# A change to a kernel

A Trainium2 kernel in raw Bass. Each change is traced through the code before it is run; then its result is given, and at the end why.

## The inputs

From the reference program:

~~~python
kernel_name = 'mk_gps_d1_gnn_r64_7f28a4'
~~~

The reference program's inputs, by name, type and shape:

~~~text
x: float32 [10000, 512]
src: int32 [12500]
dst: int32 [12500]
L0_gnn_W1: float32 [512, 1024]
L0_gnn_a_src1: float32 [4, 256]
L0_gnn_a_dst1: float32 [4, 256]
L0_gnn_b1: float32 [1024]
L0_gnn_W2: float32 [1024, 1024]
L0_gnn_a_src2: float32 [4, 256]
L0_gnn_a_dst2: float32 [4, 256]
L0_gnn_b2: float32 [1024]
L0_gnn_Wfc: float32 [1024, 512]
L0_gnn_bfc: float32 [512]
L0_mix_qkv_w: float32 [1536, 512]
L0_mix_qkv_b: float32 [1536]
L0_mix_out_w: float32 [512, 512]
L0_mix_out_b: float32 [512]
L0_mix_ln_gamma: float32 [512]
L0_mix_ln_beta: float32 [512]
L0_ffn_Wr: float32 [512, 8]
L0_ffn_br: float32 [8]
L0_ffn_W1: float32 [8, 512, 32]
L0_ffn_b1: float32 [8, 32]
L0_ffn_W2: float32 [8, 32, 512]
L0_ffn_b2: float32 [8, 512]
~~~

## The kernel

This version passes the check below. Parts that the changes do not touch are left out, as marked.

~~~python
import concourse.bass as bass
from concourse import mybir
from contextlib import ExitStack
f32 = mybir.dt.float32
f32r = mybir.dt.float32r
bf16 = mybir.dt.bfloat16
i32 = mybir.dt.int32
ALU = mybir.AluOpType
ACT = mybir.ActivationFunctionType
AX = mybir.AxisListType
P = 128
N = 10000
D = 512
HC = 1024
HEADS = 4
C = HC // HEADS
NT = -(-N // P)
LAST = N - (NT - 1) * P
NPAD = NT * P
HALF = 2 * C + 2 * HEADS
ALS, ALD = 2 * C, 2 * C + HEADS
ALS2, DEN = HALF + 2 * C, HALF + 2 * C + HEADS
ROW = 2 * HALF
# ... lines 24 to 27 left out
SLOTS = 64
NITEMS = -(-(NT + (EP * EK) // SLOTS + 4) // 4) * 4
IG = NITEMS // 4
# ... lines 31 to 33 left out
NE = 8
CAP = 3125
KD = D // P
KH = HC // P
GT = 4
NG = -(-NT // GT)
# ... lines 40 to 42 left out
def chunk_at(k):
    return k * P if k < 4 else HALF + (k - 4) * P
# ... lines 45 to 50 left out
        self.eng, self.sem, self.n, self.base = eng, sem, 0, 0
    def mark(self, ins):
        ins.then_inc(self.sem, 1)
        self.n += 1
    def sync(self):
        self.eng.wait_ge(self.sem, self.base + self.n)
    def link(self, ins):
        self.mark(ins)
        self.sync()
def semaphores(nc, stack, suffix=""):
    taken = []
    def clear():
        nc.clear_and_free_semaphores(taken)
        nc.all_engine_barrier()
    def sem(name):
        taken.append(nc.alloc_semaphore(name + suffix))
        return taken[-1]
    stack.callback(clear)
    return sem
# ... lines 70 to 72 left out
def build(nc, x, src, dst, W1, as1, ad1, b1, W2, as2, ad2, b2, Wfc, bfc, qkv_w, qkv_b, out_w, out_b,
          gamma, beta, Wr, br, fW1, fb1, fW2, fb2, out):
    h1t = nc.dram_tensor("h1_table", (NPAD, ROW), f32)
    h2t = nc.dram_tensor("h2_table", (NPAD, ROW), f32)
    yt = nc.dram_tensor("gnn_out", (NPAD, D), f32)
    xtt = nc.dram_tensor("x_norm_t_parts", (NPAD, 2 * D), f32)
    xst = nc.dram_tensor("x_sums", (NPAD, D), f32)
    slots = nc.dram_tensor("slot_table", (NITEMS * SLOTS, 1), i32)
    keep = ExitStack()
    with keep:
        def ksb(name, shape, dt=f32):
            return keep.enter_context(nc.sbuf_tensor(name, shape, dt))
        K = {}
        K["ident"] = ksb("ident", [P, P])
# ... lines 87 to 96 left out
        K["kv"] = ksb("kv", [P, KD, P + 1])
        K["incl"] = ksb("incl", [P, P])
        dram = dict(h1t=h1t, h2t=h2t, yt=yt, slots=slots, xtt=xtt, xst=xst)
        with ExitStack() as st:
            wq = st.enter_context(nc.sbuf_tensor("wq", [P, 2, KD, D], f32r))
            with ExitStack() as layers:
                raw1 = layers.enter_context(nc.sbuf_tensor("w_raw1", [P, KH, ROW], f32))
                raw = raw1[:, :, :].rearrange("p k r -> p (k r)")
                with ExitStack() as first:
                    sem = semaphores(nc, first)
# ... lines 107 to 117 left out
def edges(nc, K, pre, src, dst, dram):
    with ExitStack() as st:
        def sb(name, shape, dt=f32):
            return st.enter_context(nc.sbuf_tensor(name, shape, dt))
        sem = semaphores(nc, st)
# ... lines 123 to 132 left out
        on = sb("at_node", [EP, EK, P], bf16)
        upto = sb("so_far", [EP, NT, EK], bf16)
        rk = sb("rank", [EP, NT, EK])
        low = sb("earlier", [P, P], bf16)
        one = sb("ones_b", [P, P], bf16)
# ... lines 138 to 141 left out
        base = sb("tile_base", [P, NT])
# ... lines 143 to 145 left out
        row = sb("item_row", [1, NITEMS])
        first = sb("item_first", [1, NITEMS])
# ... lines 148 to 167 left out
        def _(e):
# ... lines 169 to 181 left out
        def _(e):
# ... lines 183 to 205 left out
            pc.mark(e.iota(par[:, :].rearrange("p (a b) -> p a b", b=2), pattern=[[0, NITEMS // 2], [1, 2]],
                           base=0, channel_multiplier=0, allow_small_or_imprecise_dtypes=True))
# ... lines 208 to 210 left out
        def _(e):
# ... lines 212 to 282 left out
        def _(e):
# ... lines 284 to 293 left out
        def _(e):
# ... lines 295 to 320 left out
def dense_in(nc, K, pre, wq, x, qkv_b, gamma, beta, bfc, out_b, coming, dram):
    with ExitStack() as st:
        def sb(name, shape, dt=f32):
            return st.enter_context(nc.sbuf_tensor(name, shape, dt))
        w1 = sb("w1", [P, 2, KD, ROW], f32r)
# ... lines 326 to 330 left out
def weights_in(nc, K, pre, st, w1, wkv, bkv, wq, qkv_b, gamma, beta):
    def sb(name, shape, dt=f32):
        return st.enter_context(nc.sbuf_tensor(name, shape, dt))
    sem = semaphores(nc, st)
    w1s, qs, arep = pre["w1"], pre["qkv"], pre["att"]
    raw = sb("qkv_t", [P, KD, 3 * D])
# ... lines 337 to 340 left out
    pst = [st.enter_context(nc.psum_tensor(f"ps_wt{i}", [P, D], f32)) for i in range(2)]
    psb = [st.enter_context(nc.psum_tensor(f"ps_wb{i}", [P, D], f32)) for i in range(2)]
    psq = st.enter_context(nc.psum_tensor("ps_qb", [P, KD], f32))
    small_in, turned, taken, q_hi, w_hi, pool_prod, folded, pool_lo, rep_ready, bias_mm, dv = (sem(n) for n in (
# ... lines 345 to 348 left out
    def part(b, i, k):
        return wq[:, i, k, :] if b == 0 else wkv[:, i, k, (b - 1) * D:b * D]
    @block.scalar
    def _(e):
# ... lines 353 to 364 left out
    def _(e):
# ... lines 366 to 374 left out
    def _(e):
# ... lines 376 to 391 left out
    def _(e):
# ... lines 393 to 407 left out
        for lo, hi in ((ALS, HALF), (ALS2, DEN)):
            c.mark(e.tensor_copy(w1[:, 0, :, lo:hi], w1s[:, :, lo:hi]))
        c.sync()
        for lo, hi in ((ALS, HALF), (ALS2, DEN)):
# ... lines 412 to 421 left out
def tiles_in(nc, K, st, stage, w1, wkv, bkv, x, bfc, out_b, coming, dram):
    raw, W, att_s, att_d = coming
    w_flat = raw[:, :, :].rearrange("p k r -> p (k r)")
    def sb(name, shape, dt=f32):
        return st.enter_context(nc.sbuf_tensor(name, shape, dt))
    sem = semaphores(nc, st)
    ps = lambda name, w=D: st.enter_context(nc.psum_tensor(name, [P, w], f32))
# ... lines 429 to 439 left out
    xt = sb("x_norm_t", [P, 2, 2, D], f32r)
# ... lines 441 to 443 left out
    one = sb("one_column", [P, 1])
    bias = sb("last_biases", [P, 2, D])
    idx = sb("slot_of", [EP, 2, 2], i32)
    psh0, psh1, psh2, psk, psg0, psg1, psg2, psg3 = (
        ps(n) for n in ("ps_h0", "ps_h1", "ps_h2", "ps_k", "ps_g0", "ps_g1", "ps_g2", "ps_g3"))
    psh, psg = (psh0, psh1, psh2), (psg0, psg1, psg2, psg3)
    pst = psh0
# ... lines 451 to 456 left out
    S = {n: sem(n) for n in names}
# ... lines 458 to 464 left out
    def _(e):
# ... lines 466 to 501 left out
    def _(e):
# ... lines 503 to 514 left out
    def _(e):
# ... lines 516 to 537 left out
        def body(i, it, p, ahead=True):
# ... lines 539 to 577 left out
    def _(e):
# ... lines 579 to 594 left out
        def low(i, p):
            e.wait_ge(S["hi_ready"], i + 1)
            e.tensor_tensor(xt[:, p, 1, :], pst[:, :], xt[:, p, 0, :].bitcast(f32), ALU.subtract).then_inc(S["lo_ready"], 1)
# ... lines 598 to 602 left out
        def body(i, it, p, ahead=True, folded=None):
# ... lines 604 to 606 left out
            e.tensor_copy(ho[:, p, DEN:ROW], K["den0"][:, bass.ds(i, 1)].to_broadcast([P, HEADS])).then_inc(S["den_ready"], 1)
# ... lines 608 to 624 left out
            e.tensor_tensor(kp[:, 1, :], kf[:, :], kp[:, 0, :].bitcast(f32), ALU.subtract).then_inc(S["kp_lo"], 1)
# ... lines 626 to 630 left out
        def low_rows(i, p):
            e.wait_ge(S["xp_hi"], i + 1)
            e.tensor_tensor(xp[:, p, 1, :], xn[:, :], xp[:, p, 0, :].bitcast(f32), ALU.subtract).then_inc(S["xp_lo"], 1)
# ... lines 634 to 667 left out
        c.base, c.n = 0, A_STEPS * TRIPS + A_START + 8 * KH
# ... lines 669 to 673 left out
        e.tensor_copy(K["kv"][:, :, P:P + 1], psh1[:, 0:KD].unsqueeze(2)).then_inc(S["kv_taken"], 1)
        e.wait_ge(S["kv_taken"], 1)
        for k in range(KD):
            e.scalar_tensor_tensor(K["kv"][:, k, 0:P], bkv[:, D + k * P:D + (k + 1) * P], K["kv"][:, k, P:P + 1], psk[:, k * P:(k + 1) * P],
                                   ALU.mult, ALU.add).then_inc(S["kv_taken"], 1)
        e.wait_ge(S["kv_taken"], KD + 1)
    @block.tensor
    def _(e):
# ... lines 682 to 690 left out
        def product(p, w, outs):
            for k in range(KD):
                for n, (a, b) in enumerate(((0, 0), (0, 1), (1, 0))):
                    for o, c0, c1 in outs:
                        last = e.matmul(o, xt[:, p, a, k * P:(k + 1) * P], w[:, b, k, c0:c1],
                                        start=(k == 0 and n == 0), stop=(k == KD - 1 and n == 2))
            return last
# ... lines 698 to 705 left out
        def body(i, p, ahead=True):
            e.wait_ge(S["lo_ready"], i + 2)
            e.wait_ge(S["h_taken"], i + 1)
            product(p, w1, [(o[:, 0:c1 - c0], c0, c1) for (c0, c1), o in zip(BANKS, psh)]).then_inc(S["h_done"], 1)
            e.wait_ge(S["kf_ready"], i + 1)
            product(p, wkv, ((psk[:, :], 0, D),)).then_inc(S["k_done"], 1)
# ... lines 712 to 723 left out
        gather_keys(NT, 0, LAST, final=True)
# ... lines 725 to 745 left out
def slots_in(nc, K, dram):
    with ExitStack() as st:
        def sb(name, shape, dt=f32):
            return st.enter_context(nc.sbuf_tensor(name, shape, dt))
        sem = semaphores(nc, st)
        raw = sb("slots_raw", [IG, 4, SLOTS], i32)
        si, di = sb("slots_src_i", [IG, 4, SLOTS], i32), sb("slots_dst_i", [IG, 4, SLOTS], i32)
        sf = sb("slots_f", [IG, 2, 4, 2, SLOTS])
        ps = [st.enter_context(nc.psum_tensor(f"ps_slots{i}", [2 * SLOTS, NITEMS], f32)) for i in range(2)]
        s_in, parts, turned, dv = (sem(n) for n in ("slots_loaded", "slots_parts", "slots_turned", "slots_dve"))
        block = st.enter_context(nc.Block())
        @block.sync
        def _(e):
            e.dma_start(raw[:, :, :], dram["slots"].ap().rearrange("(g i s) o -> i g (s o)", i=IG, s=SLOTS)).then_inc(s_in, 16)
        @block.vector
        def _(e):
# ... lines 762 to 771 left out
            e.wait_ge(turned, 1)
# ... lines 773 to 776 left out
        def _(e):
# ... lines 778 to 782 left out
            last.then_inc(turned, 1)
def gat_items(nc, K, st, layer, raw, wh, wl, bcol, bias, coming, table, result, sums):
    def sb(name, shape, dt=f32):
        return st.enter_context(nc.sbuf_tensor(f"{name}{layer}", shape, dt))
    sem = semaphores(nc, st, str(layer))
    def ps(name, rows=P):
        return st.enter_context(nc.psum_tensor(f"{name}{layer}", [rows, D], f32))
    first = layer == 1
# ... lines 791 to 793 left out
    state = sb("state", [P, 4, ROW])
# ... lines 795 to 818 left out
    ff = sb("features_t", [P, 2, D])
    ft = sb("features_t_parts", [P, 2, 2, HC], f32r)
    ho = sb("next_rows", [P, 2, OW])
    if not first:
        sx = sb("x_sum_rows", [P, 2, D])
        sums_in = [sem(f"sums_in{p}_") for p in range(2)]
    psb, psp, psa0, psa1, pst, psh0, psh1, psh2 = (ps(n) for n in ("ps_b", "ps_p", "ps_a0", "ps_a1", "ps_t", "ps_h0", "ps_h1", "ps_h2"))
    names = ("d_ready a_done s_taken e_ready x_ready p_ready b_done pt_ready c_done combined turned f_ready first_hi second_hi "
# ... lines 827 to 832 stand in the diff
    block = st.enter_context(nc.Block())
    def pairs(e):
        return e.value_load(K["nitems"][0:1, 0:1], min_val=1, max_val=NITEMS // 2 - 2)
    def base_of(e, i):
        return e.value_load(K["items"][0:1, bass.ds(i + NITEMS, 1)], min_val=0, max_val=3 * ROW)
    def tile_of(e, i):
        return e.value_load(K["items"][0:1, bass.ds(i, 1)], min_val=0, max_val=NT - 1)
    @block.sync
    def _(e):
        for p in range(2):
            e.sem_inc(h_out[p], 16 if first or p == 0 else 32)
        if not first:
            e.sem_inc(sums_in[1], 16)
        def load(i, p):
            t = tile_of(e, i)
            e.dma_start(state[:, p, :], tab[bass.ds(t * P, P), :]).then_inc(loaded[p], 16)
        def load_sums(i, p):
            t = tile_of(e, i)
            e.dma_start(sx[:, p, :], sums.ap()[bass.ds(t * P, P), :]).then_inc(sums_in[p], 16)
# ... lines 852 to 862 left out
        with e.Fori(0, n) as tt:
            it = e.snap(tt)
            for p in range(2):
# ... lines 866 to 879 left out
                e.dma_start(res[bass.ds(t * P, P), :], ho[:, p, :]).then_inc(h_out[p], 16)
                if not first:
                    load_sums(i + 2, p)
        for p in range(2):
            wait_apart(e, h_out[p], n * 16 + (16 if first or p == 0 else 32), S["ended"])
# ... lines 885 to 888 left out
    def _(e):
        e.sem_inc(S["second_ready"], 1)
        def index(i, p):
            e.tensor_copy(ix[:, p:p + 1], K["slot_src"][:, bass.ds(i, 1)]).then_inc(S["index_ready"], 1)
# ... lines 893 to 897 left out
        def others(i):
            wait_apart(e, S["n_ready"], i + 1, S["pool_apart"])
            e.tensor_copy(node[:, :], node_s[:, bass.ds(i, 1)]).then_inc(S["node_ready"], 1)
# ... lines 901 to 903 left out
        def second_low(i, p):
            wait_apart(e, S["second_hi"], i + 1, S["pool_apart"])
            e.tensor_tensor(ft[:, p, 1, D:HC], ff[:, 1, :], ft[:, p, 0, D:HC].bitcast(f32), ALU.subtract).then_inc(S["second_ready"], 1)
# ... lines 907 to 933 left out
    def _(e):
        e.sem_inc(S["pt_ready"], 1)
        e.sem_inc(S["f_ready"], 1)
# ... lines 937 to 947 left out
        def alphas(i):
            e.wait_ge(S["b_done"], i + 2)
            e.activation(pt[:, :], psp[:, 0:2 * P], ACT.Copy).then_inc(S["pt_ready"], 1)
        def features(i, j):
            n = i * 2 + j
# ... lines 953 to 959 stand in the diff
            e.wait_ge(S["f_ready"], i * 2 + j + 2)
            e.wait_ge(last_done, i + 1)
            e.activation(ft[:, p, 0, j * D:(j + 1) * D], ff[:, j, :], ACT.Copy).then_inc(S[("first_hi", "second_hi")[j]], 1)
        if first:
            e.dma_start(coming[0][:, :, :], coming[1].rearrange("(k p) n -> p k n", p=P)).then_inc(S["coming_in"], 16)
            e.wait_ge(S["w_whole"], 1)
        for k in range(KH):
            e.activation(wh[:, k, 0:WC], raw[:, k, 0:WC], ACT.Copy).then_inc(S["w_hi"], 1)
# ... lines 968 to 974 left out
        n = pairs(e)
        with e.Fori(0, n) as tt:
            it = e.snap(tt)
            for p in range(2):
                i = e.snap(it * 2 + p)
# ... lines 980 to 982 left out
                if first:
                    e.wait_ge(S["h0_done"], i + 1)
                    e.wait_ge(h_out[p], it * 16 + 16)
                    e.activation(ho[:, p, 0:CUT], psh0[:, 0:CUT], ACT.Copy).then_inc(S["h0_taken"], 1)
# ... lines 987 to 989 left out
                if first:
                    e.wait_ge(S["h1_done"], i + 1)
                    e.activation(ho[:, p, CUT:2 * CUT], psh1[:, 0:CUT], ACT.Copy).then_inc(S["h1_taken"], 1)
                    e.wait_ge(S["h2_done"], i + 3)
                    e.activation(ho[:, p, 2 * CUT:WEXT], psh2[:, 0:WEXT - 2 * CUT], ACT.Copy).then_inc(S["h2_taken"], 1)
# ... lines 995 to 997 left out
    def _(e):
        c = Chain(e, S["b_dve"])
        if first:
            e.tensor_copy(raw[:, :, ALS2:DEN], raw[:, :, ALS:ALD]).then_inc(S["w_whole"], 1)
# ... lines 1002 to 1005 left out
        c.mark(e.tensor_tensor(twin[:, :], K["ident"][:, 0:SLOTS], K["ident"][:, SLOTS:P], ALU.add))
# ... lines 1007 to 1013 left out
        e.tensor_scalar(absent[:, :, :], twin[:, :].unsqueeze(1).to_broadcast([P, HEADS, SLOTS]), NEG, None, ALU.mult).then_inc(S["neg_ready"], 1)
# ... lines 1015 to 1017 left out
        before = c.n
        def summed(i, it, p):
            e.wait_ge(S["h0_done"], i + 2)
# ... lines 1021 to 1023 left out
        def prepare(i, it, p):
# ... lines 1025 to 1031 left out
            e.tensor_tensor(y[:, :, :], twin[:, :].unsqueeze(1).to_broadcast([P, HEADS, SLOTS]),
                            yw[:, :].unsqueeze(2).to_broadcast([P, HEADS, SLOTS]), ALU.mult).then_inc(S["d_ready"], 1)
        def first_low(i, p):
            e.wait_ge(S["first_hi"], i + 1)
            e.tensor_tensor(ft[:, p, 1, 0:D], ff[:, 0, :], ft[:, p, 0, 0:D].bitcast(f32), ALU.subtract).then_inc(S["first_ready"], 1)
        def softmax_exponents(i, it, p, o):
# ... lines 1038 to 1042 left out
            bm, ba = (flat[:, bass.ds(o + k, HEADS)] for k in (ALS, ALD))
# ... lines 1044 to 1050 left out
            e.tensor_tensor(shift[:, 0:HEADS], new[:, ALD:HALF], z2[:, 0:HEADS], ALU.subtract).then_inc(S["e_ready"], 1)
            e.tensor_tensor(shift[:, HEADS:2 * HEADS], shift[:, HEADS:2 * HEADS], z2[:, 0:HEADS], ALU.subtract).then_inc(S["e_ready"], 1)
            e.tensor_tensor(ee[:, :], z2[:, HEADS:2 * HEADS], z2[:, 0:HEADS], ALU.subtract).then_inc(S["e_ready"], 1)
        def softmax_weights(i, p, o):
# ... lines 1055 to 1061 left out
            c.link(e.tensor_tensor(new[:, DEN:ROW], dn[:, 0, :], dn[:, 1, :], ALU.add))
            c.link(e.reciprocal(dn[:, 2, :], new[:, DEN:ROW]))
# ... lines 1064 to 1066 left out
            e.tensor_tensor(pr[:, :, :, :].rearrange("p a g s -> p g a s"), xe.rearrange("p (g a) s -> p g a s", g=2),
                            dn[:, 2, :].rearrange("p (g a) -> p g a", g=2).unsqueeze(3).to_broadcast([P, 2, 2, SLOTS]), ALU.mult)\
             .then_inc(S["p_ready"], 1)
        def combine(i, p, o):
# ... lines 1071 to 1073 left out
            for h in range(HEADS):
                a = (psa0, psa1)[h // 2][:, (h % 2) * C:(h % 2 + 1) * C]
                last = e.scalar_tensor_tensor(state[:, 2 + p, head_at(h):head_at(h) + C], flat[:, bass.ds(o + head_at(h), C)],
                                              cs[:, h:h + 1], a, ALU.mult, ALU.add)
            last.then_inc(S["combined"], 1)
        def weights_low(*ks):
            for k in ks:
                e.wait_ge(S["w_hi"], k + 1)
# ... lines 1082 to 1088 stand in the diff
        prepare(1, 0, 1)
        weights_low(4)
        softmax_exponents(1, 0, 1, base[1])
        combine(0, 0, base[0])
        weights_low(5)
# ... lines 1094 to 1117 stand in the diff
    @block.tensor
    def _(e):
        e.sem_inc(S["a_done"], 1)
        e.sem_inc(S["b_done"], 1)
        e.sem_inc(last_done, 2)
        def spread(i):
# ... lines 1124 to 1129 left out
        def turn_alpha(i):
            e.wait_ge(S["p_ready"], i + 1)
            wait_apart(e, S["pt_ready"], i + 1, S["pe_apart"])
            for j in range(2):
                last = e.transpose(psp[:, j * P:(j + 1) * P], pr[:, j, :, :].rearrange("p g s -> p (g s)"), K["ident"][:, :])
            last.then_inc(S["b_done"], 1)
        def aggregate(i, p):
            e.wait_ge(S["pt_ready"], i + 2)
            e.wait_ge(S["combined"], i + 1)
            for j in range(2):
                for g in range(2):
                    rows, cols = slice(g * SLOTS, (g + 1) * SLOTS), slice(j * C, (j + 1) * C)
                    last = e.matmul((psa0, psa1)[g][:, cols], pt[rows, j * P:(j + 1) * P], gr[rows, p, cols], start=True, stop=True)
# ... lines 1143 to 1152 stand in the diff
                for n, (a, b) in enumerate(((0, 0), (0, 1), (1, 0))):
                    last = e.matmul(out, ft[:, p, a, k * P:(k + 1) * P], (wh, wl)[b][:, k, c0:c1],
                                    start=(k == 0 and n == 0), stop=(k == KH - 1 and n == 2))
            return last
        e.wait_ge(S["neg_ready"], 3)
        spread(0)
# ... lines 1159 to 1164 left out
        n = pairs(e)
        with e.Fori(0, n) as tt:
            it = e.snap(tt)
            for p in range(2):
                i = e.snap(it * 2 + p)
                h0 = psh0 if first or p == 0 else psh1
# ... lines 1171 to 1175 left out
                early = (0, 1, 2) if first else (0, 1)
                product(out, p, early[:1], c0, c1)
                spread(i + 2)
                product(out, p, early[1:], c0, c1)
                aggregate(i + 1, 1 - p)
                product(out, p, [k for k in range(4) if k not in early], c0, c1)
                e.wait_ge(S["second_ready"], i + 2)
                if first:
                    product(out, p, (4, 5, 6, 7), c0, c1).then_inc(S["h0_done"], 1)
                    e.wait_ge(S["h1_taken"], i + 1)
                    c0, c1 = BANKS[1]
                    product(psh1[:, 0:c1 - c0], p, (0,), c0, c1)
                    turn(i + 1, 1 - p, 0)
                    product(psh1[:, 0:c1 - c0], p, (1, 2, 3, 4, 5, 6, 7), c0, c1).then_inc(S["h1_done"], 1)
                    e.wait_ge(S["h2_taken"], i + 1)
                    c0, c1 = BANKS[2]
                    product(psh2[:, 0:c1 - c0], p, (0,), c0, c1)
                    turn(i + 1, 1 - p, 1)
                    product(psh2[:, 0:c1 - c0], p, (1, 2, 3, 4, 5, 6, 7), c0, c1).then_inc(S["h2_done"], 1)
# ... lines 1195 to 1203 stand in the diff
        def sb(name, shape, dt=f32):
            return st.enter_context(nc.sbuf_tensor(name, shape, dt))
        T = dict(mw=sb("mix_out_w", [P, 2, KD, D], f32r), w1=sb("expert_w1", [P, 2, KD, 2 * P], f32r),
                 w2=sb("expert_w2", [P, 2, 2, D], f32r), wr=sb("router_w", [P, KD, 2 * NE], f32r),
# ... lines 1208 to 1218 stand in the diff
    ow = sb("out_w_rows", [P, KD, D])
    owt = sb("out_w_t", [P, KD, D])
    w1s, w2s, wrs, b2s = sb("ew1_stage", [P, KD, 2 * P]), sb("ew2_stage", [P, 2, D]), sb("wr_stage", [P, KD, NE]), sb("eb2_stage", [GROWS, D])
    b2h = sb("eb2_high", [GROWS, D], f32r)
    brs = sb("br_stage", [P, NE])
    bm = sb("head_mask", [P, P])
    sels = sb("rows_stage", [GROWS, 2 * P])
    heads = sb("heads_stage", [P, D])
    lows = sb("low_rows_stage", [P, GT * 8])
    kvm = sb("kv_masked", [P, KD, P])
# ... lines 1229 to 1237 stand in the diff
        e.dma_start(ow[:, :, :], out_w.rearrange("(b p) c -> p b c", p=P)).then_inc(ow_in, 16)
        for k in range(KD):
            e.dma_start(w1s[:, k, :].rearrange("p (e f) -> p e f", e=NE),
                        fW1[:, k * P:(k + 1) * P, :].rearrange("e p f -> p e f")).then_inc(rest_in, 16)
        e.dma_start(w2s[:, :, :], fW2.rearrange("e f d -> (e f) d").rearrange("(k p) d -> p k d", p=P)).then_inc(rest_in, 16)
# ... lines 1243 to 1264 stand in the diff
        c.mark(e.memset(T["b2"][:, :].bitcast(f32), 0.0))
        c.mark(e.memset(T["one"][:, :], 1.0))
# ... lines 1267 to 1274 stand in the diff
                                   pattern=[[-1, NE], [0, 32]], channel_multiplier=1))
        by_head = heads[:, :].rearrange("p (k g c) -> p k g c", k=KD, g=2)
        for j in range(GT):
            for r in (0, 8):
                c.link(e.affine_select(out=by_head, in_=by_head, compare_op=ALU.not_equal, fill=1.0, base=-32 * j - r,
                                       pattern=[[-2, KD], [-1, 2], [0, 64]], channel_multiplier=1))
        c.link(e.affine_select(out=lows[:, :].rearrange("p (j h) -> p j h", j=GT), in_=lows[:, :].rearrange("p (j h) -> p j h", j=GT),
                               compare_op=ALU.not_equal, fill=-1.0, base=-8, pattern=[[-32, GT], [-1, 8]], channel_multiplier=1))
# ... lines 1283 to 1344 stand in the diff
    rh, rs = sb("g_norm_high", [P, P], f32r), sb("g_norm_parts", [P, GN], f32r)
    hg = sb("g_hidden", [P, 2, GN])
    hs = sb("g_hidden_parts", [P, 2, 2, GN], f32r)
    bn = sb("g_bn", [P, 6])
    mv = sb("g_mean_var", [P, GT, 2])
    va, sd, r3, n3 = sb("g_var", [P, GT]), sb("g_sd", [P, GT]), sb("g_rs", [P, GT]), sb("g_shift", [P, GT])
    lg, pe, pr, s0, s1, tw, po, ga = (sb(n, [P, GT, NE]) for n in (
        "r_logits", "r_exp", "r_probs", "r_first", "r_second", "r_top", "r_pos", "r_gate"))
    m8 = sb("r_max8", [P, GT, NE])
    i8u = sb("r_index8", [P, GT, NE], mybir.dt.uint32)
    i8f = sb("r_index8_f", [P, GT, NE])
    sl = sb("r_chosen", [P, GT, NE], bf16)
    t4 = sb("r_small", [P, 4, GT])
    run = sb("r_running", [P, NE])
    lt = hg[0:2 * NE, 1, :]
    gh, g3 = sb("r_gate_high", [P, GT, NE], f32r), sb("r_gate_parts", [P, GT, GROWS])
    gs = sb("g_gate_t_parts", [GROWS, GN], f32r)
    rot = [st.enter_context(nc.psum_tensor(f"ps_rot{i}", [P, D], f32)) for i in range(4)]
    pst = [st.enter_context(nc.psum_tensor(f"ps_turn{i}", [P, D], f32)) for i in range(2)]
    pss = st.enter_context(nc.psum_tensor("ps_small", [P, D], f32))
    psc = st.enter_context(nc.psum_tensor("ps_counts", [P, D], f32))
    names = ("q_done q_ready qrelu_ready dve_apart chain_b chain_r m_done m_taken rs_ready "
             "n_done qn_ready qp_hi qp_lo o_done z_ready var_ready sd_ready zs_ready zn_ready zn_ready_pool z_turned zt_hi zt_lo "
# ... lines 1368 to 1374 stand in the diff
    TAKEN = dict(q="q_ready", h="h_taken", n="qn_ready", g="hg_ready", w="out_ready", o="z_ready")
    STAGE = dict(q=0, n=1, o=1, h=2, g=2, w=2)
    assert len(USES) % 4 == 0
    def bank(kind, j):
        return rot[USES.index((kind, j)) % 4]
# ... lines 1380 to 1383 left out
        before = u < 0
        k, m = USES[u % 4 + len(USES) - 4 if before else u]
        e.wait_ge(S[TAKEN[k]], (r if before else r + 1) * PER[k] + m + 1)
    FULL = NG - 1
    REST = NT - FULL * GT
    assert NG % 2 == 0
    block = st.enter_context(nc.Block())
    def first(n):
        return isinstance(n, int) and n == 0
    def rounds(e, body):
        body(0, 0, (True, False, False))
        body(1, 1, (True, True, False))
        with nc.Fori(0, NG // 2 - 1, engines=[e.engine], hint_back_edge=True) as t:
            h = e.snap(t)
            for p in range(2):
                body(e.snap(h * 2 + 2 + p), p, (True, True, True))
        body(NG, 0, (False, True, True))
        body(NG + 1, 1, (False, False, True))
    @block.sync
# ... lines 1403 to 1423 stand in the diff
        load(FULL)
        e.wait_ge(y_in, 16 * NG)
        e.wait_ge(t_in, 16 * GT * NG)
    @block.gpsimd
    def _(e):
# ... lines 1429 to 1431 left out
        def body(r, p, on):
            a, b, c = on
            u, g = r - 1, r - 2
            if b:
                for j in range(KD):
                    e.wait_ge(S["qp_hi"], u * KD + j + 1)
                    e.tensor_tensor(qp[:, 1, j, :], qf[:, j, :], qp[:, 0, j, :].bitcast(f32), ALU.subtract).then_inc(S["qp_lo"], 1)
            if c:
                for j in range(2):
                    e.wait_ge(S["hs_hi"], g * 2 + j + 1)
                    e.tensor_tensor(hs[:, 1, j, :], hg[:, j, :], hs[:, 0, j, :].bitcast(f32), ALU.subtract).then_inc(S["hs_lo"], 1)
# ... lines 1443 to 1447 left out
            if c:
                wait_apart(e, S["out_ready"], g * GT + 4 * GT, apart)
                if not (isinstance(g, int) and g == NG - 1):
                    e.dma_start(out[bass.ds(g * GN, GN), :].rearrange("(j p) d -> p j d", p=P), ob[:, :, :]).then_inc(stored, 16)
                else:
                    lo = FULL * GN
                    e.dma_start(out[lo:lo + (REST - 1) * P, :].rearrange("(j p) d -> p j d", p=P), ob[:, 0:REST - 1, :]).then_inc(stored, 16)
                    e.dma_start(out[(NT - 1) * P:N, :], ob[0:LAST, REST - 1, :]).then_inc(stored, 16)
        rounds(e, body)
        e.wait_ge(stored, 16 * (NG + 1))
    @block.scalar
    def _(e):
# ... lines 1460 to 1464 left out
        def query_hi(u, j):
# ... lines 1466 to 1468 left out
            e.activation(qp[:, 0, j, :], qf[:, j, :], ACT.Copy).then_inc(S["qp_hi"], 1)
        def query(r, j):
# ... lines 1471 to 1475 left out
            e.activation(bank("q", j)[:, :], bank("q", j)[:, :], ACT.Relu, bias=K["bq"][:, j:j + 1]).then_inc(S["qrelu_ready"], 1)
        def body(r, p, on):
# ... lines 1478 to 1490 left out
            if c:
                e.wait_ge(S["rt_done"], g + 1)
                e.wait_ge(S["hs_lo"], g * 2 + 2)
                e.activation(lt, pss[0:2 * NE, :], ACT.Copy).then_inc(S["lt_ready"], 1)
# ... lines 1495 to 1501 left out
            if c:
                for j in range(2):
                    e.wait_ge(S["h_done"], g * 2 + j + 1)
                    e.wait_ge(S["hs_lo"], g * 2 + j + 1)
                    e.activation(hg[:, j, :], bank("h", j)[:, :], ACT.Gelu, bias=T["b1"][:, j:j + 1]).then_inc(S["h_taken"], 1)
                for j in range(2):
# ... lines 1508 to 1510 left out
                    e.activation(hs[:, 0, j, :], hg[:, j, :], ACT.Copy).then_inc(S["hs_hi"], 1)
# ... lines 1512 to 1520 left out
    def _(e):
# ... lines 1522 to 1534 left out
        def turn_lo(g, j):
            e.wait_ge(S["zt_hi"], g * GT + j + 1)
            e.tensor_tensor(zt[:, 1, :, j * P:(j + 1) * P], pst[j % 2][:, :].rearrange("p (k n) -> p k n", k=KD),
                            zt[:, 0, :, j * P:(j + 1) * P].bitcast(f32), ALU.subtract).then_inc(S["zt_lo"], 1)
# ... lines 1539 to 1555 left out
                e.scalar_tensor_tensor(rs[rows, j * P:(j + 1) * P], rh[rows, :].bitcast(f32), T["part"][rows, 0:1], rn[rows, :],
                                       ALU.mult, ALU.add).then_inc(S["rs_ready"], 1)
        def summed(u, p, j):
            e.wait_ge(S["o_done"], u * GT + j + 1)
            if j == 0:
                e.wait_ge(y_in, u * 16 + 16)
# ... lines 1562 to 1567 left out
        def result(g, p, j):
            e.wait_ge(S["w_done"], g * GT + j + 1)
            if j == 0 and not first(g):
                e.wait_ge(stored, g * 16)
            e.tensor_tensor(ob[:, j, :], bank("w", j)[:, :], z[:, p, j, :], ALU.add).then_inc(S["out_ready"], 1)
        def body(r, p, on):
# ... lines 1574 to 1597 left out
            if c:
                e.wait_ge(S["gt_done"], g + 1)
                e.tensor_copy(gs[:, :], pss[0:GROWS, 0:GN]).then_inc(S["gs_ready"], 1)
# ... lines 1601 to 1622 left out
        def choose(g):
            e.wait_ge(S["r_done"], g + 1)
            both = pss[:, 0:GT * 2 * NE].rearrange("p (j w e) -> p j w e", j=GT, w=2)
            cb.link(e.tensor_tensor(lg[:, :, :], both[:, :, 0, :], T["br"][:, :, :], ALU.add))
# ... lines 1627 to 1629 left out
            e.tensor_tensor(lg[:, :, :], lg[:, :, :], wide(0), ALU.subtract).then_inc(S["lg_ready"], 1)
# ... lines 1631 to 1671 left out
    def _(e):
# ... lines 1673 to 1815 left out
def kernel(**inputs):
# ... lines 1817 to 1822 left out
    for name in _INS:
        a = _np.ascontiguousarray(inputs[name])
        arrays[f"in_{name}_dram"] = a
        args.append(nc.dram_tensor(f"in_{name}_dram", a.shape, _mybir.dt.from_np(a.dtype), kind="ExternalInput").ap())
    args.append(nc.dram_tensor("out_0_dram", (N, D), f32, kind="ExternalOutput").ap())
# ... lines 1828 to 1830 left out
~~~

## The check

Each version is built for the chip and then run in the instruction-level simulator with its race detector on. The run must end, and the outputs must be finite and agree with the reference within bounds. A version can fail by a data race, a semaphore race, a deadlock, NaN or inf, wrong values, a read of memory that it has not written, or a refusal by the build. The simulator fills memory that was never written with NaN and refuses most reads of bytes that still belong to an earlier tile. The race detector takes semaphore waits and drains, with what follows from them, as order. Queue order serves between TensorE's matmuls and transposes, except in the row-tile case below; on another engine it does not order a compute instruction's write after an earlier compute instruction's read, whatever the distance. It also counts as data races, when nothing orders them, two engines on one PSUM bank and 32-partition quadrant, reads included; two matmuls from different row tiles of one tiling mode into one bank and quadrant; and two Pool instructions in which different Q7 cores both read or both write the same 16 partitions, the cores being counted from each operand's start partition. A wait on an engine's compute instruction covers its earlier compute instructions. Most reads of SBUF or PSUM bytes last written under another tensor's name are refused, padding included.

## Change 1, to the kernel above

~~~diff
--- before.py
+++ after.py
@@ -827,6 +827,7 @@
              "first_ready second_ready h0_done h1_done h2_done h0_taken h1_taken h2_taken den_ready index_ready n_ready neg_ready node_ready b_dve ended pool_apart pe_apart w_whole w_hi w_lo b_in coming_in").split()
     S = {n: sem(n) for n in names}
     last_done = S["h2_done" if first else "h0_done"]
+    turned_in = (pst, pst if first else psh2)
     gathered, loaded, h_out = ([sem(f"{n}{p}_") for p in range(2)] for n in ("gathered", "loaded", "rows_out"))
     tab, res = table.ap(), result.ap()
     half_rows = tab.rearrange("n (a b) -> (n a) b", a=2)
@@ -953,7 +954,7 @@
             e.wait_ge(S["turned"], n + 1)
             e.wait_ge(S[("first_ready", "second_ready")[j]], i + 1)
             for b in range(4):
-                last = e.activation(ff[:, j, b * P:(b + 1) * P], pst[:, b * P:(b + 1) * P], ACT.Relu,
+                last = e.activation(ff[:, j, b * P:(b + 1) * P], turned_in[j][:, b * P:(b + 1) * P], ACT.Relu,
                                     bias=bcol[:, 4 * j + b:4 * j + b + 1])
             last.then_inc(S["f_ready"], 1)
         def high(i, p, j):
@@ -1082,7 +1083,7 @@
                 e.tensor_tensor(wl[:, k, 0:WC], raw[:, k, 0:WC], wh[:, k, 0:WC].bitcast(f32), ALU.subtract).then_inc(S["w_lo"], 1)
         weights_low(0, 1)
         prepare(0, 0, 0)
-        base = [base_of(e, i) for i in range(2)]
+        base = [base_of(e, i) for i in range(3)]
         softmax_exponents(0, 0, 0, base[0])
         weights_low(2, 3)
         softmax_weights(0, 0, base[0])
@@ -1094,24 +1095,30 @@
         softmax_weights(1, 1, base[1])
         weights_low(6, 7)
         start = c.n - before
+        carried = [e.alloc_register(f"carried_base{layer}_{k}") for k in range(2)]
+        for k in range(2):
+            e.reg_mov(carried[k], base[1 + k])
         n = pairs(e)
         with e.Fori(0, n) as tt:
             it = e.snap(tt)
             c.base, c.n = e.snap(it * start + (start + before)), 0
             for p in range(2):
                 i = e.snap(it * 2 + p)
+                base = base[1:] if p else [e.snap(r, min_val=0, max_val=3 * ROW) for r in carried]
                 first_low(i, p)
                 prepare(i + 2, it + 1, p)
-                base = [base[1] if p else base_of(e, i + 1), base_of(e, i + 2)]
                 if not first:
                     summed(i, it, 1 - p)
                 softmax_exponents(i + 2, it + 1, p, base[1])
                 combine(i + 1, 1 - p, base[0])
+                base.append(base_of(e, i + 3))
                 softmax_weights(i + 2, p, base[1])
                 if first:
                     t = tile_of(e, i)
                     e.wait_ge(h_out[p], it * 16 + 16)
                     e.tensor_copy(ho[:, p, DEN:ROW], K["den0"][:, bass.ds(t, 1)].to_broadcast([P, HEADS])).then_inc(S["den_ready"], 1)
+            for k in range(2):
+                e.reg_mov(carried[k], base[1 + k])
             assert c.n == start, (c.n, start)
         if not first:
             summed(e.snap(n * 2), n, 1)
@@ -1143,10 +1150,10 @@
             last.then_inc(S["c_done"], 1)
         def turn(i, p, j):
             e.wait_ge(S["combined"], i + 2)
-            e.wait_ge(S["f_ready"], i * 2 + j + 1)
+            e.wait_ge(S["f_ready"], i * 2 + j + 1 if first or (isinstance(i, int) and i == 0) else i * 2 + j)
             for b in range(4):
                 k = 4 * j + b
-                last = e.transpose(pst[:, b * P:(b + 1) * P], state[:, 2 + p, chunk_at(k):chunk_at(k) + P], K["ident"][:, :])
+                last = e.transpose(turned_in[j][:, b * P:(b + 1) * P], state[:, 2 + p, chunk_at(k):chunk_at(k) + P], K["ident"][:, :])
             last.then_inc(S["turned"], 1)
         def product(out, p, ks, c0, c1):
             for k in ks:
@@ -1195,9 +1202,8 @@
                 else:
                     product(h0[:, :], p, (4,), 0, D)
                     turn(i + 1, 1 - p, 0)
-                    product(h0[:, :], p, (5, 6), 0, D)
                     turn(i + 1, 1 - p, 1)
-                    product(h0[:, :], p, (7,), 0, D).then_inc(S["h0_done"], 1)
+                    product(h0[:, :], p, (5, 6, 7), 0, D).then_inc(S["h0_done"], 1)
 GROWS = 96
 def tail(nc, K, wq, out_w, Wr, br, fW1, fb1, fW2, fb2, out, dram):
     with ExitStack() as st:
@@ -1208,11 +1214,19 @@
                  b2=sb("expert_b2", [GROWS, D], f32r), ks=sb("ksum_by_head", [P, KD, 32]),
                  br=sb("router_b_rep", [P, GT, NE]), b1=sb("expert_b1_c", [P, 2]), sel=sb("expert_rows", [GROWS, 2 * P], f32r),
                  head=sb("head_rows", [P, D], f32r), part=sb("low_rows", [P, 1]),
-                 tri=sb("earlier_b", [P, P], bf16), one=sb("ones_bf", [P, P], bf16), i8=sb("iota_8", [P, NE]))
+                 tri=sb("earlier_b", [P, P], bf16), one=sb("ones_bf", [P, P], bf16), i8=sb("iota_8", [P, NE]),
+                 xt=sb("g_xn_t", [P, 2, KD, GT * P], f32r))
+        sem = semaphores(nc, st)
+        T["turned_in"] = sem("t_turned_in")
         with ExitStack() as prep:
-            tail_weights(nc, K, prep, T, out_w, Wr, br, fW1, fb1, fW2, fb2)
-        tail_groups(nc, K, st, T, wq, out, dram)
-def tail_weights(nc, K, st, T, out_w, Wr, br, fW1, fb1, fW2, fb2):
+            tail_weights(nc, K, prep, T, out_w, Wr, br, fW1, fb1, fW2, fb2, dram)
+        tail_groups(nc, K, st, sem, T, wq, out, dram)
+def load_turned(e, T, dram, g, last):
+    for j in range(GT):
+        row = (NT - 1) * P if last and j >= NT - (NG - 1) * GT else g * GT * P + j * P
+        e.dma_start(T["xt"][:, :, :, j * P:(j + 1) * P].bitcast(f32),
+                    dram["xtt"].ap()[bass.ds(row, P), :].rearrange("p (a k n) -> p a k n", a=2, k=KD)).then_inc(T["turned_in"], 16)
+def tail_weights(nc, K, st, T, out_w, Wr, br, fW1, fb1, fW2, fb2, dram):
     def sb(name, shape, dt=f32):
         return st.enter_context(nc.sbuf_tensor(name, shape, dt))
     sem = semaphores(nc, st)
@@ -1229,9 +1243,9 @@
     kvt = sb("kv_turned", [P, KD, P])
     pst = [st.enter_context(nc.psum_tensor(f"ps_owt{i}", [P, D], f32)) for i in range(2)]
     psm = [st.enter_context(nc.psum_tensor(f"ps_mw{i}", [P, D], f32)) for i in range(2)]
-    ow_in, rest_in, act_in, mask, turned, taken, kv_masked, products, p_taken, dv, pool = (sem(n) for n in (
-        "ow_loaded", "tail_loaded", "tail_small_loaded", "mask_ready", "ow_turned", "ow_taken", "kv_masked_ready", "mix_products",
-        "mix_taken", "tail_dve", "tail_pool"))
+    ow_in, rest_in, act_in, head_mask, mask, turned, taken, kv_masked, products, p_taken, w_hi, dv, pool = (sem(n) for n in (
+        "ow_loaded", "tail_loaded", "tail_small_loaded", "head_mask_ready", "mask_ready", "ow_turned", "ow_taken", "kv_masked_ready",
+        "mix_products", "mix_taken", "expert_w_high", "tail_dve", "tail_pool"))
     block = st.enter_context(nc.Block())
     @block.sync
     def _(e):
@@ -1243,22 +1257,29 @@
         e.dma_start(wrs[:, :, :], Wr.rearrange("(k p) e -> p k e", p=P)).then_inc(rest_in, 16)
         for r in (0, 32, 64):
             e.dma_start(b2s[r:r + NE, :], fb2).then_inc(rest_in, 16)
+        load_turned(e, T, dram, 0, False)
         e.wait_ge(rest_in, 144)
     @block.scalar
     def _(e):
         e.dma_start(brs[:, :], br.rearrange("(o c) -> o c", o=1).to_broadcast([P, NE])).then_inc(act_in, 16)
         e.dma_start(T["b1"][:, :], fb1.rearrange("e f -> (e f)").rearrange("(k p) -> p k", p=P), allow_slow_non_contiguous=True)\
          .then_inc(act_in, 16)
+        e.wait_ge(turned, 1)
+        e.activation(kvt[:, :, :], pst[0][:, :].rearrange("p (k d) -> p k d", k=KD), ACT.Copy).then_inc(taken, 1)
         for k in range(KD):
-            e.wait_ge(turned, k + 1)
-            e.activation(owt[:, k, :], pst[k % 2][:, :], ACT.Copy).then_inc(taken, 1)
-        e.wait_ge(turned, KD + 1)
-        e.activation(kvt[:, :, :], pst[0][:, :].rearrange("p (k d) -> p k d", k=KD), ACT.Copy).then_inc(taken, 1)
+            e.wait_ge(turned, k + 2)
+            e.activation(owt[:, k, :], pst[(k + 1) % 2][:, :], ACT.Copy).then_inc(taken, 1)
+        e.wait_ge(rest_in, 144)
+        e.activation(T["w1"][:, 0, :, :], w1s[:, :, :], ACT.Copy).then_inc(w_hi, 1)
+        e.activation(T["w2"][:, 0, :, :], w2s[:, :, :], ACT.Copy).then_inc(w_hi, 1)
         e.wait_ge(act_in, 32)
     @block.gpsimd
     def _(e):
         c = Chain(e, pool)
-        c.mark(e.memset(bm[:, :], 0.0))
+        c.link(e.memset(bm[:, :], 0.0))
+        c.link(e.memset(bm[0:64, 0:64], 1.0))
+        e.memset(bm[64:P, 64:P], 1.0).then_inc(head_mask, 1)
+        e.wait_ge(head_mask, 1)
         c.mark(e.memset(sels[:, :], 0.0))
         c.mark(e.memset(heads[:, :], 0.0))
         c.mark(e.memset(lows[:, :], 0.0))
@@ -1267,8 +1288,6 @@
         c.mark(e.iota(T["i8"][:, :], pattern=[[1, NE]], base=0, channel_multiplier=0, allow_small_or_imprecise_dtypes=True))
         c.sync()
         c.link(e.tensor_copy(T["tri"][:, :], K["incl"][:, :]))
-        c.link(e.memset(bm[0:64, 0:64], 1.0))
-        c.link(e.memset(bm[64:P, 64:P], 1.0))
         by_expert = sels[:, :].rearrange("p (n c) -> p n c", n=NE)
         for r in (0, 64):
             c.link(e.affine_select(out=by_expert, in_=by_expert, compare_op=ALU.not_equal, fill=1.0, base=-r,
@@ -1283,62 +1302,63 @@
         e.engine_nop().then_inc(mask, 1)
     @block.tensor
     def _(e):
-        e.wait_ge(ow_in, 16)
-        for k in range(KD):
-            if k >= 2:
-                e.wait_ge(taken, k - 1)
-            for j in range(4):
-                last = e.transpose(pst[k % 2][:, j * P:(j + 1) * P], ow[:, j, k * P:(k + 1) * P], K["ident"][:, :])
-            last.then_inc(turned, 1)
         e.wait_ge(kv_masked, 1)
-        e.wait_ge(taken, KD)
         for k in range(KD):
             last = e.transpose(pst[0][:, k * P:(k + 1) * P], kvm[:, k, :], K["ident"][:, :])
         last.then_inc(turned, 1)
-        e.wait_ge(taken, KD + 1)
+        e.wait_ge(ow_in, 16)
         for k in range(KD):
+            if k:
+                e.wait_ge(taken, k)
+            for j in range(4):
+                last = e.transpose(pst[(k + 1) % 2][:, j * P:(j + 1) * P], ow[:, j, k * P:(k + 1) * P], K["ident"][:, :])
+            last.then_inc(turned, 1)
+        for k in range(KD):
+            e.wait_ge(taken, k + 2)
             if k >= 2:
                 e.wait_ge(p_taken, k - 1)
             e.matmul(psm[k % 2][:, :], kvt[:, k, :], owt[:, k, :], start=True, stop=True).then_inc(products, 1)
     @block.vector
     def _(e):
         c = Chain(e, dv)
-        e.wait_ge(mask, 1)
+        e.wait_ge(head_mask, 1)
+        e.tensor_tensor(kvm[:, :, :], K["kv"][:, :, 0:P], bm[:, :].unsqueeze(1).to_broadcast([P, KD, P]), ALU.mult)\
+         .then_inc(kv_masked, 1)
         c.link(e.memset(T["ks"][:, :, :], 0.0))
         for k in range(KD):
             for r in (2 * k, 2 * k + 8):
                 c.mark(e.tensor_scalar(T["ks"][:, k, r:r + 2], bm[:, 0:P:64], K["kv"][:, k, P:P + 1], None, ALU.mult))
-        c.sync()
-        c.mark(e.tensor_copy(T["sel"][:, :], sels[:, :]))
-        c.mark(e.tensor_copy(T["head"][:, :], heads[:, :]))
-        c.mark(e.reduce_sum(T["part"][:, :], lows[:, :], axis=AX.X))
-        e.tensor_tensor(kvm[:, :, :], K["kv"][:, :, 0:P], bm[:, :].unsqueeze(1).to_broadcast([P, KD, P]), ALU.mult)\
-         .then_inc(kv_masked, 1)
-        e.wait_ge(rest_in, 144)
         e.wait_ge(act_in, 32)
-        pairs = ((T["w1"][:, 0, :, :], T["w1"][:, 1, :, :], w1s[:, :, :]), (T["w2"][:, 0, :, :], T["w2"][:, 1, :, :], w2s[:, :, :]),
-                 (T["wr"][:, :, 0:NE], T["wr"][:, :, NE:2 * NE], wrs[:, :, :]), (b2h[32:32 + NE, :], T["b2"][32:32 + NE, :], b2s[32:32 + NE, :]))
-        for hi, lo, s in pairs:
-            c.mark(e.tensor_copy(hi, s))
-        for r in (0, 64):
-            c.mark(e.tensor_copy(T["b2"][r:r + NE, :], b2s[r:r + NE, :]))
-        c.sync()
-        for hi, lo, s in pairs:
-            c.mark(e.tensor_tensor(lo, s, hi.bitcast(f32), ALU.subtract))
         c.mark(e.tensor_copy(T["br"][:, :, :], brs[:, :].unsqueeze(1).to_broadcast([P, GT, NE])))
         for k in range(KD):
             e.wait_ge(products, k + 1)
             c.link(e.tensor_copy(T["mw"][:, 0, k, :], psm[k % 2][:, :]))
             e.tensor_tensor(T["mw"][:, 1, k, :], psm[k % 2][:, :], T["mw"][:, 0, k, :].bitcast(f32), ALU.subtract).then_inc(p_taken, 1)
+        e.wait_ge(rest_in, 144)
+        c.mark(e.tensor_copy(T["wr"][:, :, 0:NE], wrs[:, :, :]))
+        c.mark(e.tensor_copy(b2h[32:32 + NE, :], b2s[32:32 + NE, :]))
+        e.wait_ge(mask, 1)
+        for r in (0, 64):
+            c.mark(e.tensor_copy(T["b2"][r:r + NE, :], b2s[r:r + NE, :]))
+        c.sync()
+        c.mark(e.tensor_tensor(T["wr"][:, :, NE:2 * NE], wrs[:, :, :], T["wr"][:, :, 0:NE].bitcast(f32), ALU.subtract))
+        c.mark(e.tensor_tensor(T["b2"][32:32 + NE, :], b2s[32:32 + NE, :], b2h[32:32 + NE, :].bitcast(f32), ALU.subtract))
+        for n, w, raw in ((1, "w1", w1s), (2, "w2", w2s)):
+            e.wait_ge(w_hi, n)
+            c.mark(e.tensor_tensor(T[w][:, 1, :, :], raw[:, :, :], T[w][:, 0, :, :].bitcast(f32), ALU.subtract))
+        c.mark(e.tensor_copy(T["sel"][:, :], sels[:, :]))
+        c.mark(e.tensor_copy(T["head"][:, :], heads[:, :]))
+        c.mark(e.reduce_sum(T["part"][:, :], lows[:, :], axis=AX.X))
+        c.sync()
         e.wait_ge(p_taken, KD)
-def tail_groups(nc, K, st, T, wq, out, dram):
+def tail_groups(nc, K, st, sem, T, wq, out, dram):
     def sb(name, shape, dt=f32):
         return st.enter_context(nc.sbuf_tensor(name, shape, dt))
-    sem = semaphores(nc, st)
     GN = GT * P
     yb, xn3, ob = (sb(n, [P, GT, D]) for n in ("g_y", "g_zn", "g_out"))
     z = sb("g_z", [P, 2, GT, D])
-    xt, qp, zt = (sb(n, [P, 2, KD, GN], f32r) for n in ("g_xn_t", "g_q_parts", "g_zn_t"))
+    qp, zt = (sb(n, [P, 2, KD, GN], f32r) for n in ("g_q_parts", "g_zn_t"))
+    xt = T["xt"]
     qf = sb("g_q", [P, KD, GN])
     qe = sb("g_q_exp", [P, 2, GN])
     rn = sb("g_norm", [P, P])
@@ -1368,7 +1388,8 @@
              "rt_done lt_ready r_done lg_ready re_ready sel_ready c_done c_taken gate_ready gt_done gs_ready h_done h_taken g_done "
              "hg_ready hs_hi hs_lo w_done out_ready tail_chain pe_apart_t pool_apart_t act_apart_t r_taken").split()
     S = {n: sem("t_" + n) for n in names}
-    y_in, t_in, stored = (sem("t_" + n) for n in ("y_in", "turned_in", "stored"))
+    y_in, stored = (sem("t_" + n) for n in ("y_in", "stored"))
+    t_in = T["turned_in"]
     USES = ([("n", j) for j in range(4)] + [("q", j) for j in range(4)] + [("h", 0), ("h", 1), ("o", 0), ("o", 1), ("g", 0), ("g", 1),
             ("o", 2), ("o", 3)] + [("w", j) for j in range(4)])
     PER = dict(q=4, h=2, n=4, g=2, w=4, o=4)
@@ -1403,21 +1424,15 @@
     def _(e):
         def tiles(a, g, j0, j1):
             return a[bass.ds(g * GN + j0 * P, (j1 - j0) * P), :].rearrange("(j p) d -> p j d", p=P)
-        y, turned = dram["yt"].ap(), dram["xtt"].ap()
+        y = dram["yt"].ap()
         e.sem_inc(S["q_done"], KD)
-        def load_turned(g, last):
-            for j in range(GT):
-                row = (NT - 1) * P if last and j >= REST else g * GN + j * P
-                e.dma_start(xt[:, :, :, j * P:(j + 1) * P].bitcast(f32), turned[bass.ds(row, P), :].rearrange("p (a k n) -> p a k n", a=2, k=KD))\
-                 .then_inc(t_in, 16)
         def load(r):
             last = isinstance(r, int) and r == FULL
             if not last:
                 e.wait_ge(S["q_done"], r * KD + 2 * KD)
-                load_turned(r + 1, isinstance(r, int) and r + 1 == FULL)
+                load_turned(e, T, dram, r + 1, isinstance(r, int) and r + 1 == FULL)
             e.wait_ge(S["z_ready"], r * GT + 2 * GT)
             e.dma_start(yb[:, 0:REST if last else GT, :], tiles(y, r, 0, REST if last else GT)).then_inc(y_in, 16)
-        load_turned(0, False)
         with e.Fori(0, FULL - 1) as t:
             load(e.snap(t))
         load(FULL - 1)
~~~

### Trace

1. Inventory, in diff order.
 - gat_items: `turned_in = (pst, pst if first else psh2)`. In layer 2, half j=1 moves to bank ps_h2.
 - features reads `turned_in[j]`.
 - Vector prologue: three `base_of` values instead of two. Loop: two carried registers, and a prefetch of `base_of(e, i + 3)`.
 - turn: the f_ready target falls by one in layer 2, except for integer i = 0. It writes `turned_in[j]`.
 - Layer 2 PE loop: the two turns stand together, then chunks 5, 6, 7.
 - tail: `g_xn_t` and the semaphore `t_turned_in` move out to the tail scope. `load_turned` moves out of tail_groups' sync section, and group 0 is loaded during tail_weights.
 - tail_weights: new semaphores head_mask and w_hi. kv is transposed first, ScalarE makes the high parts of w1 and w2, and the DVE and Pool orders change.
 - tail_groups: takes `sem`, `xt` and `t_in` from outside.

2. Is the relaxed f_ready wait enough? ScalarE starts with `e.sem_inc(S["f_ready"], 1)`, and each features(i, j), n = 2i+j, adds one, so features n done means f_ready ≥ n+2. In layer 2, turn n overwrites the bank last read by features n-2, so it needs f_ready ≥ n, and the code waits for `i * 2 + j`. First trip, turn(1, 1, 0): f_ready ≥ 2, features(0,0) done, last reader of ps_t. turn(1, 1, 1): ≥ 3, features(0,1) done, last reader of ps_h2. Middle, turn(11, ., 1): ≥ 23, which is features 21 = (10,1). For i = 0 the old, stricter target stays. Layer 1 keeps one bank and n+1. The bank hazard is closed by these counts.

3. Does another user touch ps_h2 in layer 2? The printed loop has `h0 = psh0 if first or p == 0 else psh1`, and the `psh2` products and copies stand under `if first`. Two full banks sit in different tensors of [P, 512] f32, 2 KiB each. Lines 1021 to 1023 and 1159 to 1164 are left out. No printed layer 2 line reads or writes psh2.

4. Can adjacent turns deadlock? turn(i+1, ., 1) needs features(i,1). PE has already passed `e.wait_ge(S["second_ready"], i + 2)`, which follows second_low(i), second_hi and so features(i,1). The target is therefore met on arrival. `turned` still rises once per turn in the order n, so features' `n + 1` is unchanged. The earlier turn may let features(i+1, 1) write ff[:,1] sooner, but features waits for second_ready ≥ i+2, after second_low(i) read it. The high copy waits for `last_done`, i+2 for item i+1: with the initial 2 that means item i-1's products are done, the previous reader of that ft slot.

5. Does chunk 7 still close the accumulation? product puts stop at k == 7, and `(5, 6, 7)` carries h0_done. The transposes go to other banks, so their start flags clear no bits of h0; the Trainium skill's PSUM page limits the clear to the bank written.

6. Base rotation. Prologue base = [b0, b1, b2], and carried = b1, b2. Trip 0, p=0, i=0: base = [b1, b2]. softmax_exponents(2) uses b2 and combine(1) uses b1, then b3 is appended. p=1, i=1: base[1:] = [b2, b3], combine(2) and softmax(3) match, and b4 is appended. carried = base[1], base[2] = b3, b4. Trip 1, i=2: combine(3) and softmax(4) match. The general trip repeats this.
 Last trip: n ≤ NITEMS//2 - 2, so i ≤ NITEMS - 5 and i+3 ≤ NITEMS - 2, inside the item table's second part. Its writers in the edges phase are partly hidden; `item_row` and `item_first` are [1, NITEMS]. The last loaded value is used nowhere. Values become registers and return through `snap`, so no stale value is used. c.n is not touched by loads, so the assert holds. The names carry the layer number.

7. Early load of xt. The DMA writes `T["xt"]` during tail_weights and is not waited there. Could prep's clear or deallocation hit it? `g_xn_t` and `t_turned_in` belong to the outer st; prep's clear holds only its own `taken`. tail_groups drops its own "turned_in" and sets `t_in = T["turned_in"]`. Count: 1 + 19 loads × 4 × 16 = 1280 = 16·GT·NG with NG = 20, so the final wait matches. Later loads still wait for q_done. `NT - (NG - 1) * GT` = 79 - 76 = 3 = REST, so the row choice is equal. DRAM rows were produced phases before.
 Space: tail_groups' total is the same. Prep grows by 16 KiB, with large stages of ow 8, owt 8, w1s 4 and w2s 4 KiB, well under tail_groups' yb, xn3, ob, z, qp and zt at 72 KiB.

8. Pool mask. bm: memset 0 linked, the [0:64] memset linked, then the [64:P] one increments head_mask and Pool waits for it. The last starts at partition 64 and so maps to other cores; the waits on both sides order it against neighbours. The vector engine's head_mask wait covers all three. `T["b2"]`, sels, heads and lows are read or written by DVE only after `e.wait_ge(mask, 1)`.

9. PE and ScalarE in prep. turned: 1 is kv into pst[0], k+2 is out_w k into pst[(k+1)%2]. k=0 uses pst[1], fresh. k=1 reuses pst[0] after taken ≥ 1. k=2 reuses pst[1] after taken ≥ 2. k=3 reuses pst[0] after taken ≥ 3. Each is the copy out of that bank. Product k waits for taken ≥ k+2, meaning kvt and owt k; k=2 waits p_taken ≥ 1, both reads of psm[0]. A cycle? kv_masked needs only head_mask; vector's products wait needs PE and ScalarE, whose rest_in wait comes after all its copies. None.

10. DVE in prep. The ks memset is linked before the column writes. br waits act_in. The mw low part reads the linked high part with one PSUM input. wr and b2h high parts are followed by `c.sync()` before their low parts. w1 and w2 low parts wait w_hi 1 and 2, from ScalarE after rest_in ≥ 144 (nine DMAs × 16). Shapes [P,4,256] and [P,2,512] agree. The removed rest_in and mask waits reappear before every user except those of bm, which the head_mask wait covers. The final sync and p_taken wait close the block.

11. Weighing. No fault follows from the printed lines. The riskiest new access is the layer 2 transpose into ps_h2, closed by f_ready ≥ 2i+j against features n-2. What remains is hidden use of psh2 and the padded item at index 2n+2. The forecast is a pass.

Verdict before the run: it passes the check (chance of passing: 86 in 100).

### Result

The version passed the check. It also gave the right result on a Trainium2 chip.

## Why change 1 passed

A near version failed with a data race:

~~~text
RaceCondition: Serialization hazard (Pool instruction with Q7 core 0 writing SBUF partitions 64-79 then Pool instruction with Q7 core 4 writing SBUF partitions 64-79): the earlier instruction is Pool instruction #1157 and engine Pool is only synchronized with Pool instructions through #1156 when the current instruction issues; two Q7 cores both reading, or both writing, the same 16 SBUF partitions at the same time can corrupt data and hang the Pool engine (seen on trn2 hardware). Make the Pool engine wait for the earlier instruction's completion before it issues the current one.
Earlier instruction:
[cut]
~~~

From that version to this one:

~~~diff
--- before.py
+++ after.py
@@ -1280,4 +1280,5 @@
         c.link(e.memset(bm[0:64, 0:64], 1.0))
         e.memset(bm[64:P, 64:P], 1.0).then_inc(head_mask, 1)
+        e.wait_ge(head_mask, 1)
         c.mark(e.memset(sels[:, :], 0.0))
         c.mark(e.memset(heads[:, :], 0.0))
~~~

The riskiest edit moves `e.memset(bm[64:P, 64:P], 1.0)` ahead of the memsets of `sels`, `heads` and `lows` and takes it out of the `c.link` chain. Pool cores are counted from the operand's start partition, a settled fact. A write starting at partition 64 therefore has core 0 on partitions 64-79, while a write starting at partition 0 has core 4 there.

The next Pool instruction is `c.mark(e.memset(sels[:, :], 0.0))`. `sels` has `GROWS = 96` rows from partition 0, so its core 4 also writes 64-79. The GPSIMD skill page says consecutive Pool instructions are no barrier between cores.

The deciding line is `e.wait_ge(head_mask, 1)`. The near version differs only by lacking it, and its message has core 0, then core 4, both writing partitions 64-79, with Pool synchronized only through #1156. The message as printed names no tensors, but the added line waits only for the memset at partition 64 and the two before it are linked, so #1157 is that memset; the later one is likely the `sels` memset, the next Pool instruction. The rule on two cores and the same 16 partitions comes from the check and the message, which reports the hazard as seen on trn2.

On the other side, `c.link` on `bm[0:64, 0:64]` and on the full `bm` memset makes Pool wait. In the earlier kernel, `c.link` on both half memsets, after `c.sync()`, gave the same protection.

The trace in hindsight. The forecast was right. Step 8 decided it: it saw that the memset "starts at partition 64 and so maps to other cores" and closed it by the waits on both sides. It did not name the cores or the partitions 64-79. The recounts hold: 1280 for `t_in` from 20 groups of 4 loads, 144 for `rest_in` from nine DMAs, features 21 for turn 23, and NITEMS - 2 for the last prefetch. Step 11 ranked the `psh2` transpose as riskiest, while the near version broke at the Pool memset. Steps 3 and 6 rested partly on left-out lines; the pass settles for the check that no hidden use of `psh2` and no bad item index trips it.

To carry over. When a Pool write that starts at a nonzero partition is moved or taken out of a chain that waits on each instruction, count the cores from each operand's start partition and check that Pool itself waits before its next instruction on those partitions. An increment meant for another engine is not such a wait.
